# A change to a kernel

A Trainium2 kernel in raw Bass. Each change is traced through the code before it is run; then its result is given, and at the end why.

## The inputs

The reference program's inputs, by name, type and shape:

~~~text
x: float32 [625, 1024]
src: int32 [20000]
dst: int32 [20000]
edge_type_2: int32 [20000]
edge_type_8: int32 [20000]
L0_gnn_ln_weight: float32 [1024]
L0_gnn_W_rel: float32 [2, 1024, 286]
L0_gnn_W_root: float32 [1024, 286]
L0_gnn_conv_bias: float32 [286]
L0_gnn_wo_weight: float32 [286, 1024]
L1_gnn_weight: float32 [8, 1024, 1024]
L1_gnn_root: float32 [1024, 1024]
L1_gnn_bias: float32 [1024]
L1_gnn_w_gate: float32 [2048, 1024]
L1_gnn_b_gate: float32 [1024]
~~~

## The kernel

This version passes the check below. Parts that the changes do not touch are left out, as marked.

~~~python
import math
from contextlib import ExitStack
import concourse.bass as bass
from concourse import mybir
ALU = mybir.AluOpType
ACT = mybir.ActivationFunctionType
AX = mybir.AxisListType
F32 = mybir.dt.float32
BF16 = mybir.dt.bfloat16
F16 = mybir.dt.float16
I32 = mybir.dt.int32
RMAX = bass.bass_isa.ReduceOp.max
P = 128
NODES, D = 625, 1024
NT = -(-NODES // P)
NPAD = NT * P
TAIL = NODES - (NT - 1) * P
EVEN = TAIL // 16 * 16
DC = D // P
HALF = D // 2
F = 286
FC = -(-F // P)
FPAD = FC * P
R0, R1 = 2, 8
EDGES = 20000
RUN = 160
EP = EDGES // RUN
# ... lines 28 to 36 left out
PCOLS = PAIR * REL_ALL
# ... lines 38 to 40 left out
BANK_COLS = NT * BANK_NODES * REL_ALL
# ... lines 42 to 49 left out
OH_RING = 3
# ... lines 51 to 62 left out
U_W0, U_WO, U_ROOT, U_REL = 0, 1, 2, 4
F3 = (1 + R0) * F
FH = F3 // 2
# ... lines 66 to 68 left out
FB = HALF // 2
KB = DC // 2
RING_W = 8
STEPS = 8
B11, T2, B21, T1, T3, T4, B12, B22 = range(STEPS)
SEVEN = U_GU - U_REL
def weight_blocks(i):
    if isinstance(i, int) and i < U_REL:
        return 4 * (i - U_ROOT)
    if isinstance(i, int) and i >= U_GU:
        return 8 + STEPS * SEVEN + 4 * (i - U_GU)
    return 8 + STEPS * (i - U_REL)
def build(nc, x_d, src_d, dst_d, t2_d, t8_d, lnw_d, wrel_d, wroot_d, cb_d, wo_d,
          w1_d, root_d, b1_d, wg_d, bg_d, out_d):
    with ExitStack() as ctx:
# ... lines 84 to 92 left out
        xT = sb("xT", [P, 2, DC, NPAD], F16)
        stage = sb("stage", [P, 2, DC * HALF], F32)
        wsplit = sb("wsplit", [P, RING_W, 2, KB * FB], F16)
# ... lines 96 to 211 left out
        psP = ps("psP", [P, NT, 512], F32)
# ... lines 213 to 274 left out
        whi_ready = sem("whi_ready")
        wlo_ready = sem("wlo_ready")
        tdiff_ready = sem("tdiff_ready")
# ... lines 278 to 283 left out
        prod = sem("prod")
        p1_ready = sem("p1_ready")
        p16_ready = sem("p16_ready")
        p167_ready = sem("p167_ready")
# ... lines 288 to 290 left out
        p_lo = sem("p_lo")
# ... lines 292 to 318 left out
        root_full = sem("root_full")
        p_hi = sem("p_hi")
        root_done = sem("root_done")
# ... lines 322 to 348 left out
        def stage_of(i, slot):
            return root_stage if isinstance(i, int) and i == U_ROOT else stage[:, slot, :]
        def raw_block(i, slot, k, f):
            v = stage_of(i, slot).rearrange("p (c f) -> p c f", c=DC)
            return v[:, k * KB:(k + 1) * KB, f * FB:(f + 1) * FB]
        def split_block(s, a):
            return wsplit[:, s, a, :].rearrange("p (c f) -> p c f", c=KB)
        def t_block(n):
            return t_tmp[n].rearrange("p (c f) -> p c f", c=KB)
        RAW = [(0, 0), (0, 1), (1, 0), (1, 1)]
# ... lines 359 to 368 stand in the diff
            k0 = sum(sum(v) for v in BESIDE[:t]) + sum(BESIDE[t][:n])
            return [(k, k % 2) for k in range(k0, k0 + BESIDE[t][n])]
        def counted(t):
            return 2 * -(-P * (t + 1) // (BATCH * PAIR)) + 4
        def agg0_bank(n):
            return psA[:, n, :] if n < 2 else psP[:, 2 + n % 3, :]
# ... lines 375 to 378 left out
        REL = U_REL
# ... lines 380 to 393 left out
        def w0_load(engine, a, n, v):
            part = slice(W0_PARTS[a][0], W0_PARTS[a][1])
            engine.dma_start(unit_weights(U_W0)[0][:, part, n * F:(n + 1) * F],
                             by_chunk(v)[:, part, :]).then_inc(w0_loaded[a], 16)
# ... lines 398 to 401 left out
        def _(sp):
# ... lines 403 to 416 left out
            def load(i, slot, src):
                if not (isinstance(i, int) and i - 2 < U_REL):
                    sp.wait_ge(wlo_ready, weight_blocks(i - 1))
                sp.dma_start(stage[:, slot, :].rearrange("p (c f) -> p c f", c=DC), src).then_inc(stage_full[slot], 16)
            def turn_x(t):
                for a, ready in ((0, x_hi), (1, x_lo)):
                    sp.wait_ge(ready, t)
                    sp.dma_start_transpose(xT[:, a, :, t * P:(t + 1) * P], x_rows[:, a, :]).then_inc(xT_ready[t], 16)
# ... lines 425 to 443 left out
            for t in range(NT):
                sp.wait_ge(x1_ready, t + 1)
                sp.dma_start(x1_home[:, t, :], x[:, t, :]).then_inc(x1_kept, 16)
                if t == 0:
                    sp.wait_ge(wlo_ready, 4)
                for a, ready in ((0, x1_hi), (1, x1_lo)):
                    sp.wait_ge(ready, t + 1)
                    sp.dma_start_transpose(xT[:, a, :, t * P:(t + 1) * P], x1_rows[:, t, a, :]).then_inc(x1T_ready[t], 16)
            sp.wait_ge(wlo_ready, weight_blocks(U_REL))
# ... lines 453 to 458 left out
            sp.wait_ge(p_lo, 5 * 2 * R1)
# ... lines 460 to 462 left out
            def turn_u(t):
                for a, ready in ((0, us_hi), (1, us_lo)):
                    sp.wait_ge(ready, t + 1)
# ... lines 466 to 468 left out
            sp.wait_ge(prod, STEPS * SEVEN)
            sp.wait_ge(wlo_ready, weight_blocks(U_GU))
# ... lines 471 to 501 left out
        def _(act):
# ... lines 503 to 523 left out
            def spread_keys(n, types, bank, gathered):
                act.wait_ge(keys_gathered, gathered)
                nc.scalar.activation(key_spread[:, :, types],
                                     psP[:, bank, 0:NWIN].unsqueeze(2).broadcast_to([P, NWIN, n]),
                                     ACT.Copy).then_inc(keys_spread, 1)
            def split_hi():
                for g in range(2):
                    act.wait_ge(turned, g + 1)
                    nc.scalar.activation(xT[:, 0, 4 * g:4 * g + 4, 0:P],
# ... lines 533 to 542 left out
            def weight_sum(i, slot, loads, parts=range(4)):
                act.wait_ge(stage_full[slot], loads)
                st = stage_of(i, slot)
                for n in parts:
                    part = slice(n * KB * FB, (n + 1) * KB * FB)
                    if isinstance(i, int) and i < U_REL:
                        act.wait_ge(w_used, 1 + slot)
                        land = sp_mem[:, (8 * slot + n) * KB * FB:(8 * slot + n + 1) * KB * FB]
                    else:
                        act.wait_ge(wsum_ready, 4 * (i - U_ROOT) + n + 1)
                        land = p_land
                        if not (isinstance(i, int) and i < U_REL + 2):
                            land = dump[:, :]
                    nc.scalar.activation(land, st[:, part], ACT.Abs,
                                         accum_out=am[:, slot, n:n + 1]).then_inc(wsum_ready, 1)
            def raw_high(i, slot):
                act.wait_ge(scale_step, 4 * i + 4)
                for n, (k, f) in enumerate(RAW):
                    b = weight_blocks(i) + n
                    if i >= U_GU:
                        act.wait_ge(prod, STEPS * (SEVEN - 1) + b % RING_W + 1)
                    nc.scalar.activation(split_block(b % RING_W, 0), raw_block(i, slot, k, f), ACT.Copy,
                                         scale=sc_f[:, scale_col(i, slot), 2:3]).then_inc(whi_ready, 1)
            def step_high(j, slot, n, first=False):
# ... lines 567 to 573 stand in the diff
                                     scale=sc_f[:, scale_col(REL, slot), 2:3]).then_inc(whi_ready, 1)
            def copy_bank(m, bank, copied):
                src = psP[:, bank, 0:BANK_COLS].rearrange("p (s n r) -> p r s n", s=NT, n=BANK_NODES)
                nc.scalar.activation(cnt[:, :, :, bass.ts(m, BANK_NODES)], src, ACT.Copy).then_inc(copied, 1)
            def copy_batch(k, b):
                for i in range(2):
                    act.wait_ge(win_counted, 2 * k + (i + 1 + 4))
# ... lines 581 to 677 left out
            weight_sum(U_REL, 0, slot_load(U_REL))
            act.wait_ge(x1_kept, 16 * NT)
            for n, ready in ((0, 1), (1, 3), (2, 4)):
                act.wait_ge(stot_ready, ready)
                nc.scalar.activation(s_mem[:, n, 0, :, :], s_tot[n], ACT.Copy).then_inc(s_hi, 1)
            act.wait_ge(scale_step, 4 * U_REL + 4)
            for n in range(4):
                step_high(0, 0, n, first=True)
            weight_sum(U_REL + 1, 1, slot_load(U_REL + 1))
            act.wait_ge(stot_ready, 4)
            act.wait_ge(root_full, 2 * NT)
            nc.scalar.activation(xT[:, 0, 0:KB, 2 * P:4 * P], s_tot[3], ACT.Copy).then_inc(s_hi, 1)
            for n in range(4, STEPS):
                step_high(0, 0, n, first=True)
            act.wait_ge(rcnt_ready, 1)
            def bank(n):
                return psP[:, n, :].rearrange("p (t f) -> p t f", t=2)
            def rel_step(j, slot, loads, settled=True, sums_first=False):
                hi = p_part[slot][0]
                def high(dst, src, gain=1.0):
                    nc.scalar.activation(dst, src, ACT.Copy, scale=gain).then_inc(p_hi, 1)
# ... lines 699 to 731 stand in the diff
            rel_step(1, 1, slot_load(U_REL + 3), settled=False)
            rel_step(2, 0, slot_load(U_REL + 4))
            with act.Fori(0, R1 - 2) as k:
                for s in range(2):
                    rel_step(3 + 2 * k + s, 1 - s, slot_load(U_REL + 5 + s) + 16 * k)
            rel_step(2 * R1 - 1, 1, slot_load(U_GU - 1))
            def gate_first(h):
                j = 2 * R1 + h
                act.wait_ge(prod, STEPS * j + 1)
                act.wait_ge(gate_f_ready, h + 1)
                if h == 0:
                    act.wait_ge(agg_full, NT * (2 * R1 - 1))
                else:
                    act.wait_ge(agg_full, NT * 2 * R1)
                nc.scalar.activation(zx[h][:, 2:4, 0:FB], bank(0), ACT.Copy,
# ... lines 747 to 753 stand in the diff
            act.wait_ge(row_scaled, 1)
            def u_high(t):
                nc.scalar.activation(us[:, 0, t, :], u[:, t, :], ACT.Copy, scale=rows_f[:, 1, 2, t:t + 1]).then_inc(us_hi, 1)
            def u_tanh(t):
                act.wait_ge(us_lo, t + 1)
                nc.scalar.activation(u[:, t, :], u[:, t, :], ACT.Tanh).then_inc(tanh_ready, 1)
# ... lines 760 to 779 left out
        def _(pe):
            pe.wait_ge(ident_ready, P // QUAD)
            def gather(out, *parts):
# ... lines 783 to 785 left out
                for n, (f, w) in enumerate(terms):
                    last = nc.tensor.matmul(out, f, w, start=(n == 0), stop=(n == len(terms) - 1))
                return last
            def turn_first():
                pe.wait_ge(xs_ready, 1)
                for g in range(2):
                    for c in range(4):
                        last = nc.tensor.transpose(psA[:, g, c * P:(c + 1) * P], xs[:, (4 * g + c) * P:(4 * g + c + 1) * P],
                                                   ident[:, :])
                    last.then_inc(turned, 1)
            def count_batch(k, b):
                pe.wait_ge(onehot_ready, k + 1)
                for i in range(2):
                    pe.wait_ge(win_copied, 2 * k + (i + 1))
                    out = psP[:, 2 * b + i, 0:BANK_COLS].rearrange("p (s n r) -> p s (n r)", s=NT, n=BANK_NODES)
                    for j in range(BANK_WINS):
                        jj = i * BANK_WINS + j
                        last = nc.tensor.matmul(out[:, :, j * PCOLS:(j + 1) * PCOLS], oh_lo[k % OH_RING][:, jj, :],
                                                oh_key[k % OH_RING][:, jj, :].rearrange("p (s w) -> p s w", s=NT),
                                                start=(j == 0), stop=False, skip_group_check=True)
                    last.then_inc(win_counted, 1)
            def count_any():
                def quad(bank, q, first):
                    pe.wait_ge(any_ready, q + 1)
                    slot = q % ANY_RING
                    for e in range(ANY):
                        last = nc.tensor.matmul(psP[:, bank, 0:BANK_COLS], ring_lo[:, slot, e, :], ring_key[:, slot, e, :],
                                                start=(first and e == 0), stop=False, skip_group_check=True)
                    last.then_inc(any_used, 1)
# ... lines 815 to 821 left out
            def product(out, lhs, i, t, cols, part=None):
                _, hi, lo = unit_weights(i)
                chunks = FC if i == U_WO else DC
                for c in part or range(chunks):
                    for a, w, first in ((0, hi, c == 0), (0, lo, False), (1, hi, False)):
                        last = nc.tensor.matmul(out, lhs[:, a, c, bass.ts(t, P)], w[:, c, cols],
                                                start=first, stop=(c == chunks - 1 and a == 1))
                return last
            def raw_product(out, lhs, i, t):
                s0 = weight_blocks(i) % RING_W
                out = out.rearrange("p (k f) -> p k f", k=2)
                for c in range(DC):
                    s, cols = s0 + 2 * (c // KB), slice(c % KB * FB, (c % KB + 1) * FB)
                    for a, b, first in ((0, 0, c == 0), (0, 1, False), (1, 0, False)):
                        last = nc.tensor.matmul(out, lhs[:, a, c, bass.ts(t, P)], wsplit[:, s:s + 2, b, cols],
                                                start=first, stop=(c == DC - 1 and a == 1))
                return last
            def raw_quarter(out, lhs, i, t, f):
                s0 = weight_blocks(i) % RING_W + f
                for c in range(DC):
                    for a, b, first in ((0, 0, c == 0), (0, 1, False), (1, 0, False)):
                        last = nc.tensor.matmul(out, lhs[:, a, c, bass.ts(t, P)],
# ... lines 844 to 846 left out
            def blocks_ready(n):
                pe.wait_ge(whi_ready, n)
                pe.wait_ge(wlo_ready, n)
            def first_tile():
                pe.wait_ge(q_done, 3)
                pe.wait_ge(turned_split, 2)
                for c in range(DC):
                    pe.wait_ge(w0_lo, c + 1)
                    for h in range(2):
                        last = product(psA[:, h, 0:FH], xT, U_W0, 0, slice(h * FH, (h + 1) * FH), (c,))
                        if c == DC - 1:
                            last.then_inc(q_full, 1)
# ... lines 859 to 861 left out
            def count_tile(t):
                for n in range(4):
# ... lines 864 to 867 left out
                    for c in range(a * DC // 2, (a + 1) * DC // 2):
                        last = product(psA[:, h, 0:FH], xT, U_W0, t, slice(h * FH, (h + 1) * FH), (c,))
                    if a:
                        last.then_inc(q_full, 1)
# ... lines 872 to 884 left out
            gather(psP[:, 4, 0:NWIN], DST64, KEY8).then_inc(keys_gathered, 1)
            gather(psP[:, 3, 0:NWIN], DST64, KEY2).then_inc(keys_gathered, 1)
            pe.wait_ge(wrong_ready, 2)
            nc.tensor.matmul(psP[0:1, 2, 0:RUN + KT], ones[0:EP, :], wrong, start=True, stop=True).then_inc(wrong_counted, 1)
# ... lines 889 to 900 left out
            def degree(r, counts):
                for t in range(NT):
                    for s in range(NT):
                        last = nc.tensor.matmul(degrees[:, r, t:t + 1], counts[:, s, t * P:(t + 1) * P], ones[:, :],
# ... lines 905 to 916 left out
            def aggregate0(t):
                for r in range(R0):
# ... lines 919 to 921 left out
                    for s in range(NT):
                        for a in range(2):
                            last = nc.tensor.matmul(agg0_bank(n)[:, 0:F], cnt2[:, r, s, t * P:(t + 1) * P],
                                                    q_part[a][:, s, r * F:(r + 1) * F],
                                                    start=(s == 0 and a == 0), stop=(s == NT - 1 and a == 1))
                    last.then_inc(agg0_full, 1)
            def turn_y(t):
# ... lines 929 to 931 left out
                for c in range(FC):
                    last = nc.tensor.transpose(psA[:, t % 2, c * P:(c + 1) * P], acc0[:, t, c * P:(c + 1) * P], ident[:, :])
                last.then_inc(y_turned, 1)
            def wo_product(t):
# ... lines 936 to 942 left out
                for n in range(2 * t, 2 * t + 2):
                    if n >= NT:
                        pe.wait_ge(wo_added, n - NT + 1)
                    product(psP[:, n % NT, :], yT, U_WO, t, slice(n % 2 * HALF, (n % 2 + 1) * HALF)).then_inc(wo_full, 1)
            def root_product(t):
                if t == 0:
                    blocks_ready(4)
                pe.wait_ge(wo_added, NT + t + 1)
                pe.wait_ge(x1T_ready[t], 32)
                raw_product(psP[:, t, :], xT, U_ROOT, t).then_inc(root_full, 1)
# ... lines 953 to 956 left out
            for r in range(R0):
                last = degree(R1 + r, cnt2[:, r, :, :])
            last.then_inc(deg0_full, 1)
# ... lines 960 to 981 left out
            def seven(j):
                first = isinstance(j, int) and j == 0
                second = isinstance(j, int) and j == 1
                gate = isinstance(j, int) and j == 2 * R1 + 1
                def part(n, bank, col, lhs, first, done=False):
                    for tt in range(len(lhs)):
                        for c in range(KB):
                            for a, b in ((0, 0), (0, 1), (1, 0)):
                                last = nc.tensor.matmul(psP[:, bank, (col + tt) * FB:(col + tt + 1) * FB], lhs[tt](a, c),
                                                        split_block(n, b)[:, c, :],
                                                        start=(first and tt == 0 and c == 0 and a == 0 and b == 0),
                                                        stop=False, skip_group_check=True)
                    return last
                def x_tiles(k, *tiles):
                    return [lambda a, c, t=t: xT[:, a, k * KB + c, t * P:(t + 1) * P] for t in tiles]
                def s_tiles(n):
# ... lines 998 to 1051 stand in the diff
                    if not (first and t < 2):
                        pe.wait_ge(agg_done, NT * j + t - 1)
                    for s in range(NT):
                        for a in range(2):
                            last = nc.tensor.matmul(psA[:, (NT * h + t) % 2, :], cnt8[:, r, s, t * P:(t + 1) * P],
                                                    p_part[h][a][:, s, :], start=(s == 0 and a == 0), stop=(s == NT - 1 and a == 1))
                    last.then_inc(agg_full, 1)
            def rel_products(j):
                seven(j)
            blocks_ready(8)
            for t in range(NT):
                pe.wait_ge(root_done, t + 1)
                raw_product(psP[:, t, :], xT, U_ROOT + 1, t).then_inc(root_full, 1)
            seven(0)
            rel_products(1)
            aggregate(0, 0, 0, first=True)
# ... lines 1068 to 1079 left out
            def gate_product(n):
                t, h = GATE[n]
                pe.wait_ge(uT_ready[t], 32)
                if t == 0:
                    blocks_ready(weight_blocks(U_GU + h) + 4)
                if n >= NT:
                    pe.wait_ge(z_done, 1 + gate_turn(n - NT))
                raw_product(psP[:, n % NT, :], uT, U_GU + h, t).then_inc(z_full, 1)
            pe.wait_ge(p167_ready, 2 * R1 + 2)
# ... lines 1089 to 1096 left out
            for f in range(2):
                pe.wait_ge(z_done, 1 + gate_turn(NT - 1 + f))
                raw_quarter(psP[:, (2 * NT - 1 + f) % NT, 0:FB], uT, U_GU + 1, NT - 1, f).then_inc(z_full, 1)
        @block.vector
        def _(dve):
# ... lines 1102 to 1106 left out
            ts, stt, tt = nc.vector.tensor_scalar, nc.vector.scalar_tensor_tensor, nc.vector.tensor_tensor
# ... lines 1108 to 1112 left out
            def row_scales(dst, bits, ready=None, least=EXP_LEAST):
# ... lines 1114 to 1116 left out
                if ready:
                    last().then_inc(ready, 1)
                    dve.wait_ge(ready, 1)
                else:
                    step(last())
            def key_rows(out, nodes):
                v = out.rearrange("p (h n r) -> p h n r", h=NT, n=nodes)
                high = iota_lo[:, 0:NT].unsqueeze(2)
                for types in (slice(0, R1), slice(R1, REL_ALL)):
                    n = types.stop - types.start
                    last = stt(v[:, :, 0, types], high.broadcast_to([P, NT, n]), 8.0,
# ... lines 1128 to 1154 left out
            for k in range(KT + 1):
                last = ts(below[:, k, :], win_row[0:EP, :], firsts[:, k:k + 1], None, ALU.is_gt)
            step(last)
            tt(starts, below[:, 0:KT, :], below[:, 1:KT + 1, :], ALU.subtract).then_inc(starts_ready, 1)
# ... lines 1159 to 1165 left out
            tt(fields[:, KEY8, :], hi_int, edges[:, TYPE8, :], ALU.add).then_inc(fields_ready, 1)
            tt(fields[:, KEY2, :], hi_int, edges[:, TYPE2, :], ALU.add).then_inc(fields_ready, 1)
# ... lines 1168 to 1170 left out
            def order_checks():
                step(ts(tops[:, :], dst[:, STEP:RUN + 1:STEP], 1, None, ALU.bitwise_or))
                tt(wrong[:, 0:RUN], dst[:, 0:RUN], dst[:, 1:RUN + 1], ALU.is_gt).then_inc(wrong_ready, 1)
                tt(wrong[:, RUN:RUN + KT], tops[:, :], dst[:, P - 1:SPAN:STEP], ALU.is_ge).then_inc(wrong_ready, 1)
            def x_low(t):
# ... lines 1176 to 1179 left out
                stt(x_rows[:, 1, :], x[:, t, :], rstd[:, 0, t:t + 1], x_rows[:, 0, :], ALU.mult, ALU.subtract).then_inc(x_lo, 1)
            def split_lo(g):
                dve.wait_ge(turned_hi, g + 1)
                stt(xT[:, 1, 4 * g:4 * g + 4, 0:P], psA[:, g, :].rearrange("p (c n) -> p c n", c=4), X_GAIN,
                    xT[:, 0, 4 * g:4 * g + 4, 0:P], ALU.mult, ALU.subtract).then_inc(turned_split, 1)
            def unit_scale(i, slot, shape_of=None):
# ... lines 1186 to 1188 left out
                if isinstance(i, int) and i <= U_WO:
                    top = ar[:, slot, 0:1]
                else:
                    nc.vector.tensor_reduce(asum[:, slot:slot + 1], ar[:, slot, :], AX.X, ALU.add).then_inc(asum_ready, 1)
# ... lines 1193 to 1198 left out
            def wo_low():
                st, hi, lo = flat_weights(U_WO)
                dve.wait_ge(wo_hi, 1)
                stt(lo, st, sc_f[:, scale_col(U_WO, 1), 2:3], hi, ALU.mult, ALU.subtract).then_inc(wo_lo, 1)
            def raw_low(i, slot, blocks=range(4)):
                for n in blocks:
                    k, f = RAW[n]
                    b = weight_blocks(i) + n
                    dve.wait_ge(whi_ready, b + 1)
# ... lines 1208 to 1214 stand in the diff
                if not (isinstance(j, int) and j == 0):
                    dve.wait_ge(wlo_ready, weight_blocks(U_REL + j))
                tt(t_block(0), raw_block(REL, slot, 0, 1), raw_block(REL, slot, 0, 0), ALU.subtract).then_inc(tdiff_ready, 1)
                dve.wait_ge(tdiff_ready, 4 * j + 1)
# ... lines 1219 to 1231 stand in the diff
            dve.sem_inc(any_copied, 2)
            dve.sem_inc(q_done, 3)
            low_table = iota_lo[:, :].rearrange("p (a b) -> p a b", b=SUB).unsqueeze(1).broadcast_to([P, BATCH, P // SUB, SUB])
            key_table = win_key[:, :].rearrange("p (a r) -> p a r", r=REL_ALL).unsqueeze(1).broadcast_to(
                [P, BATCH, NT * PAIR, REL_ALL])
            def onehot_batch(k):
# ... lines 1238 to 1241 left out
                tt(oh_lo[k % OH_RING].rearrange("p j (a b) -> p j a b", b=SUB), low_table, low, ALU.is_equal)
                tt(oh_key[k % OH_RING].rearrange("p j (a r) -> p j a r", r=REL_ALL), key_table, key,
                   ALU.is_equal).then_inc(onehot_ready, 1)
            def onehot_any():
                e = slice(0, RUN)
                nc.vector.tensor_copy(any_f[:, :, 0], fields[:, LOW, e]).then_inc(any_keys, 1)
                tt(any_f[:, :, 1], fields[:, DST64, e], fields[:, KEY8, e], ALU.add).then_inc(any_keys, 1)
                tt(any_f[:, :, 2], fields[:, DST64, e], fields[:, KEY2, e], ALU.add).then_inc(any_keys, 1)
# ... lines 1250 to 1257 left out
                with dve.Fori(0, BANKS) as g:
                    base = any_base[0:EP, bass.ts(g, 1)]
                    with dve.Fori(0, RUN // ANY) as p:
# ... lines 1261 to 1263 left out
                        for n in range(ANY):
# ... lines 1265 to 1267 left out
                            for a, types in ((1, slice(0, R1)), (2, slice(R1, REL_ALL))):
                                last = ts(key[:, :, types], table[:, :, types], base, any_f[:, i, a:a + 1],
                                          ALU.add, ALU.is_equal)
                        last.then_inc(any_ready, 1)
            def first_sums(t, h):
# ... lines 1273 to 1276 left out
                stt(q_part[1][:, t, cols], src, PROD_GAIN, q_part[0][:, t, cols], ALU.mult, ALU.subtract).then_inc(q_done, 1)
            st0, hi0, lo0 = unit_weights(U_W0)
            def w0_sum(a, c0, c1):
                part = slice(c0, c1)
                dve.wait_ge(w0_loaded[a], 48)
                nc.vector.tensor_reduce(am0[:, part], st0[:, part, :], AX.X, ALU.add,
# ... lines 1283 to 1295 left out
            nc.vector.tensor_reduce(flag[:, :], psP[0:1, 2, 0:RUN + KT], AX.X, ALU.max).then_inc(flag_ready, 1)
# ... lines 1297 to 1308 left out
            def w0_low(*chunks):
                for c in chunks:
                    dve.wait_ge(w0_hi, c + 1)
                    stt(lo0[:, c, :], st0[:, c, :], w0_scale[:, c:c + 1], hi0[:, c, :], ALU.mult, ALU.subtract).then_inc(w0_lo, 1)
# ... lines 1313 to 1375 left out
            def y_low(t):
                dve.wait_ge(y_hi, t + 1)
                tt(yT[:, 1, :, t * P:(t + 1) * P], psA[:, t % 2, 0:FPAD].rearrange("p (c n) -> p c n", c=FC),
                   yT[:, 0, :, t * P:(t + 1) * P], ALU.subtract).then_inc(y_lo, 1)
# ... lines 1380 to 1400 left out
            def wo_add(t, h):
# ... lines 1402 to 1405 left out
                stt(xv, psP[:, n % NT, :], cy[:, t:t + 1], xv, ALU.mult, ALU.add).then_inc(wo_added, 1)
# ... lines 1407 to 1414 left out
            def x1_low(t):
                dve.wait_ge(x1_ready, t + 1)
                dve.wait_ge(x1_hi, t + 1)
                stt(x1_rows[:, t, 1, :], x[:, t, :], X1_GAIN, x1_rows[:, t, 0, :], ALU.mult, ALU.subtract).then_inc(x1_lo, 1)
# ... lines 1419 to 1436 left out
            def root_out(h, t):
                k = NT * h + t + 1
                dve.wait_ge(root_full, k)
                stt(u[:, t, h * HALF:(h + 1) * HALF], psP[:, t, :], ci[:, 3:4], vec[:, h * HALF:(h + 1) * HALF],
                    ALU.mult, ALU.add).then_inc(root_done, 1)
            def root_factor(h):
                if h:
                    dve.wait_ge(root_done, NT)
                step(ts(ci[:, 3:4], sc_f[:, scale_col(REL, h), 3:4], 1.0 / X1_GAIN, None, ALU.mult))
            def x_block(a, k, b):
                return xT[:, a, k * KB:(k + 1) * KB, 2 * b * P:2 * (b + 1) * P]
            A11, A12, A21, A22 = (0, 0), (1, 0), (0, 1), (1, 1)
            def s_sum(n, plus, other, op):
                step(tt(s_tot[n], x_block(0, *plus), x_block(0, *other), op))
                step(tt(s_tot[n], s_tot[n], x_block(1, *plus), ALU.add))
                tt(s_tot[n], s_tot[n], x_block(1, *other), op).then_inc(stot_ready, 1)
            def agg_coef(j, r, slot):
                if not (isinstance(j, int) and j == 0):
                    dve.wait_ge(agg_done, NT * j)
                ts(coef[:, :], rcnt[:, r, :], sc_f[:, scale_col(REL, slot), 3:4], 1.0 / (X1_GAIN * PROD1_GAIN),
                   ALU.mult, ALU.mult).then_inc(coef_ready, 1)
            def agg_add(j, h, *tiles):
                if tiles[0] == 0:
                    dve.wait_ge(coef_ready, j + 1)
                for t in tiles:
                    uv = u[:, t, h * HALF:(h + 1) * HALF]
                    dve.wait_ge(agg_full, NT * j + t + 1)
                    stt(uv, psA[:, (NT * h + t) % 2, :], coef[:, t:t + 1], uv, ALU.mult, ALU.add).then_inc(agg_done, 1)
            def s_low(n, hi, lo):
                dve.wait_ge(s_hi, n + 1)
                tt(lo, s_tot[n], hi, ALU.subtract).then_inc(s_lo, 1)
            def bank(n):
                return psP[:, n, :].rearrange("p (t f) -> p t f", t=2)
            def rel_step(j, slot, agg=None, sums_first=False):
                hi, lo = p_part[slot]
                left, right, low_rows, high_rows = slice(0, FB), slice(FB, HALF), slice(0, 2), slice(2, 4)
                def rest(n, rows, cols, src, gain=1.0):
                    dve.wait_ge(p_hi, 5 * j + n)
                    stt(lo[:, rows, cols], src, gain, hi[:, rows, cols], ALU.mult, ALU.subtract).then_inc(p_lo, 1)
                if agg:
                    agg_coef(agg[0], agg[1], 1 - slot)
                def sum_16():
                    dve.wait_ge(prod, STEPS * j + 2)
                    dve.wait_ge(p1_ready, j + 1)
                    stt(p16_tmp, bank(1), PROD1_GAIN, p1_tmp, ALU.mult, ALU.add).then_inc(p16_ready, 1)
                def sum_22():
                    dve.wait_ge(prod, STEPS * j + 5)
                    stt(p1_tmp, bank(1), PROD1_GAIN, p1_tmp, ALU.mult, ALU.add).then_inc(p167_ready, 1)
                    dve.wait_ge(p167_ready, j + 1)
                    stt(c22[:, :, :], bank(2), PROD1_GAIN, p1_tmp, ALU.mult, ALU.add).then_inc(c22_ready, 1)
                if sums_first:
                    if j:
                        dve.wait_ge(p_lo, 5 * j)
# ... lines 1490 to 1519 stand in the diff
                if agg:
                    if sums_first:
                        agg_add(agg[0], 1 - slot, 0)
                    rest(4, *short)
# ... lines 1524 to 1538 stand in the diff
            for t in range(4):
                dve.wait_ge(x1T_ready[t], 32)
            s_sum(0, A11, A21, ALU.subtract)
            s_sum(3, A22, A21, ALU.add)
            root_out(0, 1)
            dve.wait_ge(stot_ready, 2)
            step(tt(s_tot[1], s_tot[3], x_block(0, *A11), ALU.subtract))
            tt(s_tot[1], s_tot[1], x_block(1, *A11), ALU.subtract).then_inc(stot_ready, 1)
            root_out(0, 2)
            dve.wait_ge(stot_ready, 3)
            step(tt(s_tot[2], x_block(0, *A12), s_tot[1], ALU.subtract))
            tt(s_tot[2], s_tot[2], x_block(1, *A12), ALU.add).then_inc(stot_ready, 1)
# ... lines 1551 to 1553 left out
            root_out(0, 4)
            unit_scale(U_REL, 0)
            dve.wait_ge(x1_kept, 16 * NT)
            first_diffs(0, 0)
            root_factor(1)
            root_out(1, 0)
            for n in range(2):
# ... lines 1561 to 1571 stand in the diff
            step(ts(rc, psC[:, 0:R1 * NT], 1.0, None, ALU.max))
            nc.vector.reciprocal(rc, rc).then_inc(rcnt_ready, 1)
            dve.wait_ge(rcnt_ready, 1)
            s_low(3, xT[:, 0, 0:KB, 2 * P:4 * P], xT[:, 1, 0:KB, 2 * P:4 * P])
            for n in range(4, STEPS):
                step_low(0, 0, n)
            rel_step(0, 0, sums_first=True)
            rel_step(1, 1, (0, 0), sums_first=True)
# ... lines 1580 to 1584 left out
            def bias_of(h, f):
                return vec[:, h * HALF + f * FB:h * HALF + (f + 1) * FB].unsqueeze(1).broadcast_to([P, 2, FB])
            def gate_factor(h):
                ts(gate_f[:, h:h + 1], sc_f[:, scale_col(REL, h), 3:4], 1.0 / X1_GAIN, None,
                   ALU.mult).then_inc(gate_f_ready, 1)
                dve.wait_ge(gate_f_ready, h + 1)
            def gate_16(h):
                j, f = 2 * R1 + h, gate_f[:, h:h + 1]
                dve.wait_ge(prod, STEPS * j + 2)
                dve.wait_ge(p1_ready, j + 1)
                stt(zx[h][:, 0:2, FB:HALF], bank(1), f, zx[h][:, 2:4, 0:FB], ALU.mult, ALU.add).then_inc(p16_ready, 1)
            def gate_11(h):
                j, f = 2 * R1 + h, gate_f[:, h:h + 1]
                dve.wait_ge(prod, STEPS * j + 3)
                stt(zx[h][:, 0:2, 0:FB], bank(0), f, bias_of(h, 0), ALU.mult, ALU.add)
            def gate_22(h):
                j, f = 2 * R1 + h, gate_f[:, h:h + 1]
                dve.wait_ge(prod, STEPS * j + 5)
                left, right = zx[h][:, 2:4, 0:FB], zx[h][:, 2:4, FB:HALF]
                stt(left, bank(1), f, left, ALU.mult, ALU.add).then_inc(p167_ready, 1)
                dve.wait_ge(p167_ready, j + 1)
                stt(right, bank(2), f, left, ALU.mult, ALU.add).then_inc(c22_ready, 1)
            def gate_21(h):
                j, f = 2 * R1 + h, gate_f[:, h:h + 1]
                left, right = zx[h][:, 2:4, 0:FB], zx[h][:, 2:4, FB:HALF]
                dve.wait_ge(prod, STEPS * j + 6)
                stt(left, bank(3), f, left, ALU.mult, ALU.add).then_inc(c21_ready, 1)
            def gate_12(h):
                j, f = 2 * R1 + h, gate_f[:, h:h + 1]
                left, right = zx[h][:, 2:4, 0:FB], zx[h][:, 2:4, FB:HALF]
                dve.wait_ge(c22_ready, j + 1)
                tt(right, right, bias_of(h, 1), ALU.add)
                dve.wait_ge(c21_ready, j + 1)
                tt(left, left, bias_of(h, 0), ALU.add)
                right = zx[h][:, 0:2, FB:HALF]
                dve.wait_ge(prod, STEPS * (j + 1))
                dve.wait_ge(p16_ready, j + 1)
                stt(right, bank(2), f, right, ALU.mult, ALU.add).then_inc(c12_ready, 1)
                stt(zx[h][:, 4, :], psP[:, 4, :], f, vec[:, h * HALF:(h + 1) * HALF], ALU.mult, ALU.add)
                dve.wait_ge(c12_ready, j + 1)
                tt(right, right, bias_of(h, 1), ALU.add).then_inc(zx_done, 1)
            agg_coef(2 * R1 - 1, R1 - 1, 1)
# ... lines 1627 to 1652 stand in the diff
            for t in range(NT):
                step(nc.vector.tensor_reduce(rowmax[:, 1, t:t + 1], u[:, t, :], AX.X, ALU.max, apply_absolute_value=True))
                if t == 3:
                    gate_16(1)
            row_scales([rows[:, 1, a, :] for a in range(4)], rowmax[:, 1, :].bitcast(I32), row_scaled)
            def u_low(t):
                dve.wait_ge(us_hi, t + 1)
                stt(us[:, 1, t, :], u[:, t, :], rows_f[:, 1, 2, t:t + 1], us[:, 0, t, :], ALU.mult, ALU.subtract).then_inc(us_lo, 1)
# ... lines 1661 to 1670 left out
            step(ts(cz[:, 0, :], rows_f[:, 1, 3, :], sc_f[:, scale_col(REL, 0), 3:4], None, ALU.mult))
            def tanh_less_x(t):
                dve.wait_ge(x1_back[t], 16)
                dve.wait_ge(tanh_ready, t + 1)
                tt(u[:, t, :], u[:, t, :], x[:, t, :], ALU.subtract).then_inc(diff_ready, 1)
# ... lines 1676 to 1679 left out
            step(ts(cz[:, 1, :], rows_f[:, 1, 3, :], sc_f[:, scale_col(REL, 1), 3:4], None, ALU.mult))
# ... lines 1681 to 1684 left out
            def z_end(t, h, f, bank, full, done=None):
                c = slice(0, HALF) if f is None else slice(f * FB, (f + 1) * FB)
                cols = slice(h * HALF + c.start, h * HALF + c.stop)
                dve.wait_ge(z_full, full)
                z = stt(zx[h][:, t, c], psP[:, bank, 0:c.stop - c.start], cz[:, h, t:t + 1], zx[h][:, t, c], ALU.mult, ALU.add)
# ... lines 1690 to 1694 left out
                step(tt(zx[h][:, t, c], zx[h][:, t, c], u[:, t, cols], ALU.mult))
                step(stt(x[:, t, cols], x[:, t, cols], 2.0, zx[h][:, t, c], ALU.mult, ALU.add))
            def z_ahead(t, h):
                cols = slice(h * HALF, (h + 1) * HALF)
                dve.wait_ge(diff_ready, t + 1)
                step(tt(zx[h][:, t, :], zx[h][:, t, :], u[:, t, cols], ALU.mult))
                step(stt(x[:, t, cols], x[:, t, cols], 2.0, zx[h][:, t, :], ALU.mult, ALU.add))
            def z_last(t, h, f, bank, full):
                c = slice(f * FB, (f + 1) * FB)
                cols = slice(h * HALF + c.start, h * HALF + c.stop)
                dve.wait_ge(z_full, full)
                step(stt(zx[h][:, t, c], psP[:, bank, 0:FB], cz[:, h, t:t + 1], u[:, t, cols], ALU.mult, ALU.mult))
                step(tt(x[:, t, cols], x[:, t, cols], zx[h][:, t, c], ALU.add))
# ... lines 1708 to 1735 left out
            for h in range(2):
                xv = x[:, t, h * HALF:(h + 1) * HALF]
                ts(xv, xv, mv[:, 1, t, 0:1], rstd[:, 2, t:t + 1], ALU.subtract, ALU.mult).then_inc(last_ready, 1)
# ... lines 1739 to 1755 left out
~~~

## The check

Each version is built for the chip and then run in the instruction-level simulator with its race detector on. The run must end, and the outputs must be finite and agree with the reference within bounds. A version can fail by a data race, a semaphore race, a deadlock, NaN or inf, wrong values, a read of memory that it has not written, or a refusal by the build. The simulator fills memory that was never written with NaN and refuses most reads of bytes that still belong to an earlier tile. The race detector takes semaphore waits and drains, with what follows from them, as order. Queue order serves between TensorE's matmuls and transposes, except in the row-tile case below; on another engine it does not order a compute instruction's write after an earlier compute instruction's read, whatever the distance. It also counts as data races, when nothing orders them, two engines on one PSUM bank and 32-partition quadrant, reads included; two matmuls from different row tiles of one tiling mode into one bank and quadrant; and two Pool instructions in which different Q7 cores both read or both write the same 16 partitions, the cores being counted from each operand's start partition. A wait on an engine's compute instruction covers its earlier compute instructions. Most reads of SBUF or PSUM bytes last written under another tensor's name are refused, padding included.

## Change 1, to the kernel above

~~~diff
--- before.py
+++ after.py
@@ -359,10 +359,15 @@
         def step_block(i, slot, n):
             if n in (T1, T3):
                 return t_block(0)
-            if n == T2:
+            if n in (T2, T4):
                 return t_block(1)
-            return raw_block(i, slot, *{B11: (0, 0), B12: (0, 1), B21: (1, 0), B22: (1, 1), T4: (1, 0)}[n])
-        TDIFF = {T1: 1, T2: 2, T4: 3, T3: 4}
+            return raw_block(i, slot, *{B11: (0, 0), B12: (0, 1), B21: (1, 0), B22: (1, 1)}[n])
+        TDIFF = {T1: 1, T2: 2, T3: 3, T4: 4}
+        FIRST_ORDER = (B11, T2, B21, T1, T3, T4, B12, B22)
+        ORDER = (T2, T1, T3, T4, B11, B12, B21, B22)
+        FREE = {B11: 7, T2: 2, B21: 8, T1: 4, T3: 5, T4: 6, B12: 7, B22: 8}
+        def split_at(j, n):
+            return (FIRST_ORDER if isinstance(j, int) and j == 0 else ORDER).index(n) + 1
         def scale_col(i, slot):
             return i if i <= U_WO else 2 + slot
         def part_batches(t, n):
@@ -567,7 +572,7 @@
                 if first:
                     act.wait_ge(root_full, NT if n < 4 else 2 * NT)
                 else:
-                    act.wait_ge(prod, STEPS * (j - 1) + n + 1)
+                    act.wait_ge(prod, STEPS * (j - 1) + FREE[n])
                 if n in TDIFF:
                     act.wait_ge(tdiff_ready, 4 * j + TDIFF[n])
                 nc.scalar.activation(split_block(n, 0), step_block(REL, slot, n), ACT.Copy,
@@ -699,33 +704,33 @@
                 act.wait_ge(prod, STEPS * j + 1)
                 nc.scalar.activation(p1_tmp, bank(0), ACT.Copy, scale=PROD1_GAIN).then_inc(p1_ready, 1)
                 act.wait_ge(scale_step, 4 * (j + U_REL + 1) + 4)
-                step_high(j + 1, 1 - slot, 0)
-                step_high(j + 1, 1 - slot, 1)
+                step_high(j + 1, 1 - slot, T2)
                 act.wait_ge(prod, STEPS * j + 3)
                 if settled:
                     act.wait_ge(agg_full, NT * (j - 1))
                 high(hi[:, 0:2, 0:FB], bank(0), PROD1_GAIN)
-                step_high(j + 1, 1 - slot, 2)
-                step_high(j + 1, 1 - slot, 3)
+                step_high(j + 1, 1 - slot, T1)
+                step_high(j + 1, 1 - slot, T3)
                 if sums_first:
                     weight_sum(j + (U_REL + 2), slot, loads, parts=(0, 1))
                 act.wait_ge(c22_ready, j + 1)
                 high(hi[:, 2:4, FB:HALF], c22[:, :, :])
+                step_high(j + 1, 1 - slot, T4)
                 if sums_first:
                     weight_sum(j + (U_REL + 2), slot, loads, parts=(2, 3))
                     act.wait_ge(prod, STEPS * (j + 1))
                     high(hi[:, 4, :], psP[:, 4, :], PROD1_GAIN)
-                step_high(j + 1, 1 - slot, 4)
                 act.wait_ge(c21_ready, j + 1)
                 high(hi[:, 2:4, 0:FB], p1_tmp)
-                step_high(j + 1, 1 - slot, 5)
+                step_high(j + 1, 1 - slot, B11)
+                step_high(j + 1, 1 - slot, B12)
                 if not sums_first:
                     act.wait_ge(prod, STEPS * (j + 1))
                     high(hi[:, 4, :], psP[:, 4, :], PROD1_GAIN)
                 act.wait_ge(c12_ready, j + 1)
                 high(hi[:, 0:2, FB:HALF], p16_tmp)
-                step_high(j + 1, 1 - slot, 6)
-                step_high(j + 1, 1 - slot, 7)
+                step_high(j + 1, 1 - slot, B21)
+                step_high(j + 1, 1 - slot, B22)
                 if not sums_first:
                     weight_sum(j + (U_REL + 2), slot, loads)
             rel_step(0, 0, slot_load(U_REL + 2), settled=False, sums_first=True)
@@ -747,7 +752,7 @@
                                      scale=gate_f[:, h:h + 1]).then_inc(p1_ready, 1)
             gate_first(0)
             act.wait_ge(scale_step, 4 * (U_GX + 1) + 4)
-            for n in range(STEPS):
+            for n in ORDER:
                 step_high(2 * R1 + 1, 1, n)
             weight_sum(U_GU, 0, slot_load(U_GU))
             gate_first(1)
@@ -998,54 +1003,69 @@
                     return [lambda a, c, t=t: s_mem[:, n, a, c, t * P:(t + 1) * P] for t in range(2)]
                 S3, S2, S4 = range(3)
                 Z, X, Y, W, V = range(NT)
-                b0 = weight_blocks(U_REL + j)
+                def ready(n):
+                    blocks_ready(weight_blocks(U_REL + j) + split_at(j, n))
+                def wide(k, n0, n1, start, stop=False):
+                    for c in range(KB):
+                        for a, b in ((0, 0), (0, 1), (1, 0)):
+                            last = nc.tensor.matmul(psP[:, V, :].rearrange("p (k f) -> p k f", k=2),
+                                                    xT[:, a, k * KB + c, (NT - 1) * P:NT * P],
+                                                    wsplit[:, n0:n1 + 1:n1 - n0, b, c * FB:(c + 1) * FB],
+                                                    start=(start and c == 0 and a == 0 and b == 0),
+                                                    stop=False, skip_group_check=True)
+                    return last
                 if first:
                     pe.wait_ge(root_done, NT + 1)
                 elif gate:
                     pe.wait_ge(zx_done, 1)
                 else:
                     pe.wait_ge(p_lo, 5 * (j - 1) + 1)
-                blocks_ready(b0 + 1)
-                part(B11, Z, 0, x_tiles(0, 0, 1), True)
-                if second:
-                    pe.wait_ge(p167_ready, j)
-                    blocks_ready(b0 + 2)
-                    part(T2, X, 0, s_tiles(S2), True)
-                if first:
-                    pe.wait_ge(root_done, 2 * NT)
-                elif not gate:
-                    pe.wait_ge(p_lo, 5 * (j - 1) + (3 if second else 4))
-                part(B11, V, 0, x_tiles(0, 4), True).then_inc(prod, 2 if second else 1)
+                ready(B11)
+                last = part(B11, Z, 0, x_tiles(0, 0, 1), True)
+                if gate:
+                    last = part(B11, V, 0, x_tiles(0, 4), True)
+                last.then_inc(prod, 1)
                 if first:
                     pe.wait_ge(s_lo, 3)
+                    pe.wait_ge(root_done, NT + 2)
                 else:
                     pe.wait_ge(p167_ready, j)
-                if not second:
-                    blocks_ready(b0 + 2)
-                    part(T2, X, 0, s_tiles(S2), True).then_inc(prod, 1)
-                blocks_ready(b0 + 3)
-                part(B21, V, 0, x_tiles(1, 4), False)
+                ready(T2)
+                part(T2, X, 0, s_tiles(S2), True).then_inc(prod, 1)
+                ready(B21)
+                if gate:
+                    part(B21, V, 0, x_tiles(1, 4), False)
                 pe.wait_ge(p1_ready, j + 1)
                 part(B21, Z, 0, x_tiles(1, 0, 1), False).then_inc(prod, 1)
                 if first:
                     pe.wait_ge(s_lo, 4)
+                    pe.wait_ge(root_done, 2 * NT)
                 else:
                     pe.wait_ge(c12_ready, j)
-                blocks_ready(b0 + 4)
+                ready(T1)
                 part(T1, Y, 0, x_tiles(0, 2, 3), True).then_inc(prod, 1)
-                blocks_ready(b0 + 5)
+                ready(T3)
                 pe.wait_ge(p16_ready, j + 1)
                 part(T3, X, 0, s_tiles(S3), False).then_inc(prod, 1)
-                blocks_ready(b0 + 6)
+                ready(T4)
                 if not first:
                     pe.wait_ge(c21_ready, j)
                 part(T4, W, 0, x_tiles(1, 2, 3), True).then_inc(prod, 1)
-                blocks_ready(b0 + 7)
-                part(B12, V, 1, x_tiles(0, 4), False).then_inc(prod, 1)
-                blocks_ready(b0 + 8)
+                ready(B12)
+                if gate:
+                    part(B12, V, 1, x_tiles(0, 4), False).then_inc(prod, 1)
+                else:
+                    if not first:
+                        pe.wait_ge(p_lo, 5 * (j - 1) + (3 if second else 4))
+                    wide(0, B11, B12, True).then_inc(prod, 1)
+                ready(B22)
                 pe.wait_ge(c22_ready, j + 1)
-                part(B22, Y, 0, s_tiles(S4), False)
-                part(B22, V, 1, x_tiles(1, 4), False).then_inc(prod, 1)
+                last = part(B22, Y, 0, s_tiles(S4), False)
+                if gate:
+                    last = part(B22, V, 1, x_tiles(1, 4), False)
+                else:
+                    last = wide(1, B21, B22, False)
+                last.then_inc(prod, 1)
             def aggregate(j, r, h, first=False):
                 pe.wait_ge(p_lo, 5 * (j + 1))
                 for t in range(NT):
@@ -1208,7 +1228,7 @@
                     stt(split_block(b % RING_W, 1), raw_block(i, slot, k, f), sc_f[:, scale_col(i, slot), 2:3],
                         split_block(b % RING_W, 0), ALU.mult, ALU.subtract).then_inc(wlo_ready, 1)
             def step_low(j, slot, n):
-                dve.wait_ge(whi_ready, weight_blocks(U_REL + j) + n + 1)
+                dve.wait_ge(whi_ready, weight_blocks(U_REL + j) + split_at(j, n))
                 stt(split_block(n, 1), step_block(REL, slot, n), sc_f[:, scale_col(REL, slot), 2:3],
                     split_block(n, 0), ALU.mult, ALU.subtract).then_inc(wlo_ready, 1)
             def first_diffs(j, slot):
@@ -1219,13 +1239,12 @@
                 tt(t_block(1), raw_block(REL, slot, 1, 1), t_block(0), ALU.subtract).then_inc(tdiff_ready, 1)
             def third_diff(j, slot):
                 dve.wait_ge(tdiff_ready, 4 * j + 2)
-                dve.wait_ge(wlo_ready, weight_blocks(U_REL + j) + B21 + 1)
-                v = raw_block(REL, slot, 1, 0)
-                tt(v, v, t_block(1), ALU.subtract).then_inc(tdiff_ready, 1)
+                dve.wait_ge(wlo_ready, weight_blocks(U_REL + j) + split_at(j, T1))
+                tt(t_block(0), raw_block(REL, slot, 1, 1), raw_block(REL, slot, 0, 1), ALU.subtract).then_inc(tdiff_ready, 1)
             def fourth_diff(j, slot):
                 dve.wait_ge(tdiff_ready, 4 * j + 3)
-                dve.wait_ge(wlo_ready, weight_blocks(U_REL + j) + T1 + 1)
-                tt(t_block(0), raw_block(REL, slot, 1, 1), raw_block(REL, slot, 0, 1), ALU.subtract).then_inc(tdiff_ready, 1)
+                dve.wait_ge(wlo_ready, weight_blocks(U_REL + j) + split_at(j, T2))
+                tt(t_block(1), raw_block(REL, slot, 1, 0), t_block(1), ALU.subtract).then_inc(tdiff_ready, 1)
             dve.sem_inc(win_counted, 4)
             dve.sem_inc(win_copied, 4)
             dve.sem_inc(any_used, ANY_RING)
@@ -1490,30 +1509,28 @@
                     sum_16()
                 unit_scale(j + (U_REL + 1), 1 - slot, REL)
                 first_diffs(j + 1, 1 - slot)
-                step_low(j + 1, 1 - slot, 0)
                 if not sums_first:
                     sum_16()
-                step_low(j + 1, 1 - slot, 1)
+                step_low(j + 1, 1 - slot, T2)
                 rest(1, low_rows, left, bank(0), PROD1_GAIN)
-                step_low(j + 1, 1 - slot, 2)
+                step_low(j + 1, 1 - slot, T1)
+                third_diff(j + 1, 1 - slot)
                 if sums_first:
                     sum_22()
-                third_diff(j + 1, 1 - slot)
-                step_low(j + 1, 1 - slot, 3)
+                step_low(j + 1, 1 - slot, T3)
                 fourth_diff(j + 1, 1 - slot)
                 if not sums_first:
                     sum_22()
                 short = (4, slice(0, HALF), psP[:, 4, :], PROD1_GAIN)
                 rest(2, high_rows, right, c22[:, :, :])
-                if not sums_first:
-                    step_low(j + 1, 1 - slot, 4)
+                step_low(j + 1, 1 - slot, T4)
                 dve.wait_ge(prod, STEPS * j + 6)
                 stt(p1_tmp, bank(3), PROD1_GAIN, p1_tmp, ALU.mult, ALU.add).then_inc(c21_ready, 1)
-                if sums_first:
-                    if not agg:
-                        rest(3, *short)
-                    step_low(j + 1, 1 - slot, 4)
+                if sums_first and not agg:
+                    rest(3, *short)
                 rest(3 if agg else 4, high_rows, left, p1_tmp)
+                step_low(j + 1, 1 - slot, B11)
+                step_low(j + 1, 1 - slot, B12)
                 dve.wait_ge(prod, STEPS * (j + 1))
                 dve.wait_ge(p16_ready, j + 1)
                 stt(p16_tmp, bank(2), PROD1_GAIN, p16_tmp, ALU.mult, ALU.add).then_inc(c12_ready, 1)
@@ -1524,15 +1541,12 @@
                 rest(5, low_rows, right, p16_tmp)
                 if agg and not sums_first:
                     agg_add(agg[0], 1 - slot, 0)
-                step_low(j + 1, 1 - slot, 5)
+                step_low(j + 1, 1 - slot, B21)
                 if agg:
                     agg_add(agg[0], 1 - slot, 1)
-                step_low(j + 1, 1 - slot, 6)
+                step_low(j + 1, 1 - slot, B22)
                 if agg:
-                    agg_add(agg[0], 1 - slot, 2)
-                step_low(j + 1, 1 - slot, 7)
-                if agg:
-                    agg_add(agg[0], 1 - slot, 3, 4)
+                    agg_add(agg[0], 1 - slot, 2, 3, 4)
             dve.wait_ge(bias_loaded, 16)
             root_factor(0)
             root_out(0, 0)
@@ -1561,11 +1575,11 @@
                 step_low(0, 0, n)
             root_out(1, 1)
             step_low(0, 0, 2)
-            third_diff(0, 0)
             root_out(1, 2)
             step_low(0, 0, 3)
             root_out(1, 3)
             root_out(1, 4)
+            third_diff(0, 0)
             fourth_diff(0, 0)
             dve.wait_ge(deg_full, R1)
             rc = rcnt[:, :, :].rearrange("p r t -> p (r t)")
@@ -1627,26 +1641,25 @@
             gate_factor(0)
             unit_scale(U_GX + 1, 1)
             first_diffs(2 * R1 + 1, 1)
-            step_low(2 * R1 + 1, 1, 0)
             gate_16(0)
-            step_low(2 * R1 + 1, 1, 1)
+            step_low(2 * R1 + 1, 1, T2)
             dve.wait_ge(gate_bias_loaded, 16)
             gate_11(0)
-            step_low(2 * R1 + 1, 1, 2)
+            step_low(2 * R1 + 1, 1, T1)
             third_diff(2 * R1 + 1, 1)
-            step_low(2 * R1 + 1, 1, 3)
+            step_low(2 * R1 + 1, 1, T3)
             fourth_diff(2 * R1 + 1, 1)
             gate_22(0)
-            step_low(2 * R1 + 1, 1, 4)
+            step_low(2 * R1 + 1, 1, T4)
             gate_21(0)
+            step_low(2 * R1 + 1, 1, B11)
+            step_low(2 * R1 + 1, 1, B12)
             gate_12(0)
             agg_add(2 * R1 - 1, 1, 0)
-            step_low(2 * R1 + 1, 1, 5)
+            step_low(2 * R1 + 1, 1, B21)
             agg_add(2 * R1 - 1, 1, 1)
-            step_low(2 * R1 + 1, 1, 6)
-            agg_add(2 * R1 - 1, 1, 2)
-            step_low(2 * R1 + 1, 1, 7)
-            agg_add(2 * R1 - 1, 1, 3, 4)
+            step_low(2 * R1 + 1, 1, B22)
+            agg_add(2 * R1 - 1, 1, 2, 3, 4)
             gate_factor(1)
             unit_scale(U_GU, 0)
             dve.wait_ge(agg_done, 2 * R1 * NT)
~~~

### Trace

1. Hunks in order.
- `step_block`: T4 now reads `t_block(1)` instead of raw (1,0). `TDIFF` swaps T3 and T4. `FIRST_ORDER`, `ORDER`, `FREE` and `split_at` are new.
- `step_high`: the wait on `prod` uses `FREE[n]`.
- ACT `rel_step` and the gate loop: splits reordered.
- PE `seven`: waits use `ready(n)`. Tile 4 (bank V = `psP[:, 4, :]`) is computed by `wide` at the end, except for the gate unit j=17. Root waits are staged.
- DVE `step_low`, `third_diff`, `fourth_diff`: new waits and targets.
- DVE `rel_step` and gate sequence: splits reordered and some `agg_add` calls merged; in the first unit `third_diff(0, 0)` moved to after `root_out(1, 4)`.

2. Order counts. `B11, T2, B21, T1, T3, T4, B12, B22 = range(STEPS)` equals `FIRST_ORDER`, so the `range` loops for j=0 match `split_at(0, n)=n+1`. For j≥1, ACT issues T2, T1, T3, T4, B11, B12, B21, B22. DVE `rel_step` lists T2, T1, T3, T4, B11, B12, B21, B22, and the gate part does the same. All three agree with `ORDER`. A symbolic j fails `isinstance(j, int)` and takes `ORDER`; j=0 is never symbolic on the printed lines.

3. Does `FREE` cover each slot's last read? The increments in `seven` are B11 1, T2 2, B21 3, T1 4, T3 5, T4 6, B12 7, B22 8. `wide(0, B11, B12, True)` reads slots 0 and 6 before increment 7. `wide(1, B21, B22, False)` reads slots 2 and 7 before 8. `FREE` gives 7, 7, 8, 8, and 2, 4, 5, 6 for T2, T1, T3, T4. The old `n + 1` would have freed B11 at 1. The DVE write of the lo half waits on `whi_ready`, which follows ACT's wait. DVE's read of the old hi half is covered because PE waited on `wlo_ready` before the increment.

4. `raw_high` still waits `STEPS * (SEVEN - 1) + b % RING_W + 1`: 137 for slot 0 and 139 for slot 2. Could `wide` at j=17 still need slot 0? `gate` is true at j=2*R1+1=17. There B11 goes to Z and V before increment 1, B21 to V and Z before 3, and B12 and B22 are read before 7 and 8. Slots 0 to 7 are free at 137 to 144, which closes it. j=16 takes `wide`, and its successor uses `FREE`.

5. The temporaries, j≥1. `first_diffs` waits for all earlier `wlo_ready`, then t0=B12−B11 and t1=B22−t0 (`tdiff` 4j+1, 4j+2). `third_diff` overwrites t0 after `wlo_ready` base+2. `step_low(T1)` had waited `whi_ready` base+2, so both the ACT and the DVE read of T1 are finished, and the wait on `4*j+2` covers the read of t0 while t1 was made. `fourth_diff` makes t1 = B21−t1 after `wlo_ready` base+1 (T2), with both reads of T2 finished. T3 = B22−B12 and T4 = B21−T2 keep their old values. ACT waits `tdiff_ready` +3 for T3 and +4 for T4; DVE's lows follow through `whi_ready`.

6. The temporaries, j=0: T1 is position 4 and T2 position 2. `third_diff(0, 0)` stands after `step_low(0, 0, 3)`, so its wait can be met. ACT's steps 4 to 7 need `tdiff` 3 and 4, which need `root_out(1, 4)`, hence `root_full` 10. PE issues those root products before `seven(0)`, and nothing there needs blocks beyond 8.

7. Does a reload of `stage` overtake a raw read? SP waits `wlo_ready` at `weight_blocks(i - 1)`, the end of unit i−2. The fourth difference precedes T4's low, which counts into that total. Ordered.

8. `wide` shapes: `0:7:6` gives slots 0 and 6; `2:8:5` gives 2 and 7. The moving operand is [128, 2, 256], 512 columns, and the output is one 2 KiB fp32 bank. The slot step is 6·2048=12288 elements, within the 16-bit step. The row tile is t=4 of `xT`. Column half 0 gets x1·B11+x2·B21 and half 1 gets x1·B12+x2·B22. `start` is true only on the first matmul, clearing the bank's written bits; the others in `wide(0)` add, and so does all of `wide(1)`. In the gate form, half 1 starts with clear bits and overwrites, as the Trainium skill's PSUM page describes for disjoint columns after one first matmul.

9. Bank V's readers: at j=0, `root_done` 10 is awaited before T1, hence before `wide`. At j=1, `p_lo` 3 is needed; DVE at j=0 does rest 1, 2, 3 (short), so the third covers bank 4, and that rest waits for ACT's third high. At j≥2, the short one is `rest(4, *short)` and PE waits 5(j−1)+4. At j=17, `zx_done` 1 comes after `gate_12(0)` read `psP[:, 4, :]`.

10. Other banks. Z: `root_done` 6, later `p_lo` 5(j−1)+1, later `zx_done`. X: at j=0 `root_done` 7 now stands before T2; later `p167_ready` j, incremented after the last read of bank 1. Y: `root_done` 10 or `c12_ready` j. W: the same 10, then `c21_ready` j. Within a unit, B21 waits `p1_ready`, T3 waits `p16_ready`, and B22 waits `c22_ready` before adding into Y.

11. Is there a cycle through the late B11 split? PE at j+1 opens with `ready(B11)`, base+5. ACT's B11 needs `prod` 8j+7 and `c21_ready`. DVE gives c21 at `prod` 8j+6, after T4's low, whose high needs 8j+6 and `tdiff` 4. PE reaches 8j+8 with blocks split during the previous `rel_step`, plus `c22_ready`, and DVE produces that from 8j+5. At j=0 ACT waits `prod` 8 before B11; PE reaches 8 without B11 of j=1, and DVE's `rest(3, *short)` comes after c21 was incremented. No cycle.

12. Aggregation: `aggregate(0, 0, 0, first=True)` runs after `rel_products(1)` and before unit 2. DVE at j=1 waits for `agg_full` only after `prod` 16. Tile t needs `agg_done` t−1, given by adds 0, 1, 2 in turn; B21 and B22 lows between them need only c12 and ACT's fifth high. Merging 2, 3, 4 keeps the order. The later PE schedule (lines 1068 to 1079) is left out, but the old DVE order also put adds before splits that the next `seven` needed, so the new order asks nothing earlier of it.

13. Gate, j=16 and splits of 17: ACT's T2 waits `prod` 130, T4 134, B11 135, B22 136. DVE's `gate_16` needs 130, `gate_11` 131, `gate_22` 133, `gate_21` 134, `gate_12` 136, each reachable before `seven(17)`. The definitions of `t_tmp` and its possible aliases are left out, and no collision follows from a printed line.

14. Forecast: every slot, temporary and bank checked has an ordering line, and the arithmetic is unchanged. The riskiest new access is `wide` reading B11 and B21 late; `FREE` (7 and 8) and the `gate` branch close it. An unseen alias of `t_tmp[1]`, live longer now, is the remaining doubt. The version is expected to pass.

Verdict before the run: it passes the check (chance of passing: 85 in 100).

### Result

The version passed the check. It also gave the right result on a Trainium2 chip.

## Why change 1 passed

A near version failed with a data race:

~~~text
PsumBankConflict: PSUM bank conflict (core 0): PE WRITE(psP) and the earlier DVE READ(psP) both use PSUM bank 1, partitions 0-31, and nothing orders them: the earlier instruction is DVE instruction #288 and engine PE is only synchronized with DVE instructions through #287.
[cut]
~~~

From that version to this one:

~~~diff
--- before.py
+++ after.py
@@ -1028,4 +1028,5 @@
                 if first:
                     pe.wait_ge(s_lo, 3)
+                    pe.wait_ge(root_done, NT + 2)
                 else:
                     pe.wait_ge(p167_ready, j)
@@ -1228,5 +1229,5 @@
                         split_block(b % RING_W, 0), ALU.mult, ALU.subtract).then_inc(wlo_ready, 1)
             def step_low(j, slot, n):
-                dve.wait_ge(whi_ready, weight_blocks(U_REL + j) + n + 1)
+                dve.wait_ge(whi_ready, weight_blocks(U_REL + j) + split_at(j, n))
                 stt(split_block(n, 1), step_block(REL, slot, n), sc_f[:, scale_col(REL, slot), 2:3],
                     split_block(n, 0), ALU.mult, ALU.subtract).then_inc(wlo_ready, 1)
~~~

The easiest place to break was unit 0's first write to bank 1. The passing kernel put `pe.wait_ge(root_done, 2 * NT)` ahead of the bank V part, so all ten root reads were over before T2. The change moves that wait down to T1, while T2 writes `psP[:, X, :]`, bank 1, which `root_out(1, 1)` reads. That read raises `root_done` to 7. The B11 wait, `NT + 1`, asks for 6 only; the new `pe.wait_ge(root_done, NT + 2)` asks for 7.

The near version lacks this line, and its message names PE writing bank 1 against an unordered DVE read, with order reaching only #287. #288 is likely `root_out(1, 1)`: on DVE it directly follows the `step_low(0, 0, n)` loop whose second split `ready(T2)` awaits. The deciding rule is the check's bank-and-quadrant rule, and the Trainium skill's PSUM page makes such an overlap a hardware error.

The near version also keeps `n + 1` in `step_low`. For units after 0, B11's low would wait for one split of its unit although its high comes fifth. The message shown does not cover that; its separate effect was not run.

The trace in hindsight. The forecast was right. Step 10 decided it: "at j=0 `root_done` 7 now stands before T2", which matches the bank 1 conflict of the near version. Step 2 compared the split orders but did not test `split_at` inside `step_low` on its own.

Step 12 is false in "need only c12 and ACT's fifth high": those splits' highs also wait `prod` at 8j+8 through `FREE`, a value DVE has already awaited, so nothing breaks. Step 12 also leaned on the left-out PE schedule, and step 13 left open an alias of `t_tmp`; the pass settles both for the check. The other numbers recount correctly.

To carry over. When a broad wait is moved later past a matmul group, list each PSUM bank the groups ahead of it write, and find for each bank the wait that covers its last reader on another engine.
